# A change to a kernel

A Trainium2 kernel in raw Bass. Each change is traced through the code before it is run; then its result is given, and at the end why.

## The inputs

From the reference program:

~~~python
kernel_name = 'mk_decoder_preln_d1_seqx_r4_104d21'
~~~

The reference program's inputs, by name, type and shape:

~~~text
x: float32 [8, 512, 256]
ctx_1024: float32 [8, 512, 256]
mask_BxSxS2_ik1: int32 [8, 512, 512]
L0_attn_ln_g: float32 [256]
L0_attn_ln_b: float32 [256]
L0_attn_w_qkvb: float32 [256, 1024]
L0_attn_b_qkvb: float32 [1024]
L0_attn_w_out: float32 [256, 256]
L0_attn_b_out: float32 [256]
L0_xattn_gamma: float32 [256]
L0_xattn_beta: float32 [256]
L0_ffn_ln_g: float32 [256]
L0_ffn_ln_b: float32 [256]
L0_ffn_w1: float32 [1024, 256]
L0_ffn_w2: float32 [256, 1024]
~~~

## The kernel

This version passes the check below. Parts that the changes do not touch are left out, as marked.

~~~python
import math
from contextlib import ExitStack
import numpy as np
import concourse.bass as bass
from concourse import mybir
F32 = mybir.dt.float32
BF16 = mybir.dt.bfloat16
I32 = mybir.dt.int32
ALU = mybir.AluOpType
ACT = mybir.ActivationFunctionType
AX = mybir.AxisListType
P = 128
B, S, D = 8, 512, 256
NH, HD = 16, 16
NW = S // P
NT = B * NW
DC = D // P
FF = 1024
FC = FF // P
CT = 16
NCK = S // CT
CW = NH * CT
CONSTS = 16
SEED = float(0x5F3759DF)
# ... lines 25 to 37 left out
ORDER = [(0, 0), (0, 1), (0, 2), (1, 0), (1, 1), (1, 2), (0, 3), (1, 3)] + [(b, w) for b in range(2, B) for w in range(NW)]
# ... lines 39 to 62 left out
class Chain:
    def __init__(self, engine, sem):
        self.engine, self.sem, self.k = engine, sem, 0
    def issue(self, instruction):
        self.k += 1
        instruction.then_inc(self.sem, 1)
        return self.k
    def need(self, place):
        self.engine.wait_ge(self.sem, place)
    def __call__(self, instruction):
        self.need(self.issue(instruction))
    def restart(self):
        self.engine.sem_clear(self.sem)
        self.k = 0
def decoder(nc, x, ctx, mask, ln_g, ln_b, w_qkvb, b_qkvb, w_out, b_out, x_gamma, x_beta,
# ... lines 78 to 83 left out
    with ExitStack() as stack:
        def sb(name, shape, dt=F32):
            return stack.enter_context(nc.sbuf_tensor(name, shape, dt))
        def sem(name):
            return stack.enter_context(nc.semaphore(name))
# ... lines 89 to 119 left out
        def take(n):
            at[0] += n
            assert at[0] <= ARENA
            return arena[:, at[0] - n:at[0]]
        y = arena[:, ARENA - NT * D:ARENA].rearrange("p (n d) -> p n d", n=NT)
        xc = y
# ... lines 126 to 131 left out
        sq = take(CW)
        betas_at = at[0]
        beta = [take(CW) for _ in range(4)]
        attn = [take(NH * P) for _ in range(2)]
        PR = take(1920)
        third = at[0]
        G1, G2, G3, G4 = take(1024), take(512), take(512), take(128)
        prod = take(1024)
        red = take(128)
        assert at[0] - third >= NW * (D + S)
        sexp_flat, kexp_flat, wq_flat = take(NH * P), take(NH // 2 * P), take(DC * 4 * D)
        sexp = sexp_flat.rearrange("p (h n) -> p h n", h=NH)
        kexp = kexp_flat.rearrange("p (b n) -> p b n", b=NH // 2)
# ... lines 145 to 150 stand in the diff
            ctx_s.append(arena[:, c0:c0 + NW * D].rearrange("p (k n) -> p k n", k=NW))
            mask_s.append(arena[:, m0:m0 + NW * S].bitcast(I32).rearrange("p (w n) -> p w n", w=NW))
        ctxT = [wq_flat[:, k * DC * S:(k + 1) * DC * S].rearrange("p (c n) -> p c n", c=DC) for k in range(2)]
        logit = [PR[:, k * S:(k + 1) * S] for k in range(2)]
        nmax, psumr, rsum = ([PR[:, 2 * S + 4 * e + k:2 * S + 4 * e + k + 1] for k in range(4)] for e in range(3))
# ... lines 156 to 160 left out
        gT = take(NT * FF)
# ... lines 162 to 170 left out
        kq = [padded[:, 2 * k + 1, :] for k in range(4)]
# ... lines 172 to 174 left out
        qe = take_work(2 * CW).rearrange("p (f e t) -> p f e t", f=DC, e=2)
# ... lines 176 to 234 left out
        flag = few(2, I32)
        ps = [stack.enter_context(nc.psum_tensor(f"ps{k}", [P, 512], F32)) for k in range(4)]
        psG = stack.enter_context(nc.psum_tensor("psG", [P, 1024], F32))
        psX = stack.enter_context(nc.psum_tensor("psX", [P, 512], F32))
        psY = stack.enter_context(nc.psum_tensor("psY", [P, 512], F32))
        psT = [psG[:, 0:512], psG[:, 512:1024]]
        psO = [psX[:, 0:D], psY[:, 0:D]]
        tok_ps = [ps[3], psX, psY]
        psS, psR = ps[3], [psX, psY]
        (consts, dve, pool_own, tern_ready, tern_T, tern_out, abs_ready, abs_sum,
         stat_ready, biases_ready, factors_ready, rounded, bounded, x_sums) = [sem(n) for n in (
             "consts dve pool_own tern_ready tern_T tern_out abs_ready abs_sum "
             "stat_ready biases_ready factors_ready rounded bounded x_sums").split()]
# ... lines 248 to 256 stand in the diff
             "xn_ready xr_ready").split()]
        (s_mm, uT_mm, g1_mm, g2_mm, ret_mm, rn_T, att_mm, k_mm, q_mm, beta_mm, n_mm, o_mm, w_mm, xn_T) = [
            sem(n) for n in ("s_mm uT_mm g1_mm g2_mm ret_mm rn_T att_mm k_mm q_mm beta_mm n_mm o_mm w_mm "
                             "xn_T").split()]
        att_masked, xb_ready, seeded, half_masked, pool_chain = (sem(n) for n in "att_masked xb_ready seeded half_masked pool_chain".split())
        ctx_in = [sem(f"ctx_in{k}") for k in range(4)]
        (ctx_T, ctxT_ready, q_ready, q_T, qT_ready, logit_mm, logit_ready, prob_ready,
         prob_T, probT_ready, pv_ready, y_ready) = [sem(n) for n in (
             "ctx_T ctxT_ready q_ready q_T qT_ready logit_mm logit_ready prob_ready "
             "prob_T probT_ready pv_ready y_ready").split()]
        (hq_ready, hq_T, hqT_ready, up_mm, act_own, gabs,
         gr_ready, gc_ready, ga_ready, gd_ready, down_mm, out_ready, stored) = [sem(n) for n in (
             "hq_ready hq_T hqT_ready up_mm act_own gabs "
             "gr_ready gc_ready ga_ready gd_ready down_mm out_ready stored").split()]
        yn_ready, hr_ready, tok_mm, picked, cand_ready = [sem(n) for n in "yn_ready hr_ready tok_mm picked cand_ready".split()]
        (means_known, squares_known, q_known, yn_known, hn_known, hn_ready, xbeta_ready, y_scaled, x2_ready, h_scaled,
         h_ready, h_last, habs_ready, cand_taken) = [sem(n) for n in (
             "means_known squares_known q_known yn_known hn_known hn_ready xbeta_ready y_scaled x2_ready h_scaled "
             "h_ready h_last habs_ready cand_taken").split()]
        found = sem("found")
        part = [sem(f"part{k}") for k in range(2)]
        whole = [sem(f"whole{k}") for k in range(2)]
        slow_part = [sem(f"slow_part{k}") for k in range(2)]
        slow_whole = [sem(f"slow_whole{k}") for k in range(2)]
        slow_own = [sem(f"slow_own{k}") for k in range(2)]
        scale_ready = [sem(f"scale_ready{k}") for k in range(2)]
# ... lines 283 to 299 left out
        def load_x(engine, k, b):
            first, last = X_GROUPS[k]
            rows = x[b:b + 1, first * CT:last * CT, :].rearrange("a (n t) d -> t (a n) d", t=CT)
            engine.dma_start(xc[b * CT:(b + 1) * CT, first:last, :], rows).then_inc(x_in[k], 16)
        @block.sync
        def _(sp):
            for b in range(B // 2):
                load_x(sp, 0, b)
            for c in range(DC):
                sp.dma_start(wq_s[:, c, :], w_qkvb[c * P:(c + 1) * P, :]).then_inc(w_in, 16)
            for b in range(B):
                load_x(sp, 1, b)
            sp.dma_start(wo_s, w_out.rearrange("(c p) n -> p c n", p=P)).then_inc(wo_in, 16)
            sp.dma_start(bb_s, everywhere(b_out)).then_inc(wo_in, 16)
            for b in range(B):
                load_x(sp, 2, b)
            sp.dma_start(wraw[0], w1.rearrange("(c p) n -> p c n", p=P)).then_inc(wraw_in, 16)
            sp.dma_start(wraw[1], w2.rearrange("(c p) n -> p c n", p=P)).then_inc(wraw_in, 16)
            def context(b):
                sp.dma_start(ctx_s[b % 4], ctx_v[:, b:b + 1].rearrange("p a k d -> p (a k) d")).then_inc(ctx_in[b % 4], 16)
                sp.dma_start(mask_s[b % 4], mask_v[:, b:b + 1].rearrange("p a w t -> p (a w) t")).then_inc(ctx_in[b % 4], 16)
            for j in range(NCK):
                w, c = j // 8, j % 8
                if j == 10:
                    sp.wait_ge(tern_ready, 8)
                    for b in range(2):
                        context(b)
                if j == NCK - 2:
                    sp.wait_ge(ret_mm, NCK)
                    for t, vec in ((xg_s, x_gamma), (xb_s, x_beta), (fg_s, f_g), (fb_s, f_b)):
                        sp.dma_start(t[:, :], everywhere(vec)).then_inc(const_in, 16)
                if j == NCK - 1:
                    sp.wait_ge(u_done, NCK)
                    context(2)
                sp.wait_ge(x_done, j + 1)
                for b in range(B):
                    sp.dma_start(xs[c * CT:(c + 1) * CT, w * B + b, :], xc[b * CT:(b + 1) * CT, j, :]).then_inc(xs_in[w], 16)
            sp.wait_ge(o_mm, NCK)
            context(3)
            for b in range(4, B):
                sp.wait_ge(pv_ready, LAST[b - 4] + 1)
                context(b)
            with sp.Fori(0, NW) as w:
                with sp.Fori(0, B) as b:
                    sp.wait_ge(out_ready, w * B + b + 1 + C)
                    sp.dma_start(out_v[:, bass.ds(w, 1), bass.ds(b, 1)].rearrange("p a c d -> p (a c) d"),
                                 xs[:, bass.ds(w * B + b, 1), :]).then_inc(stored, 16)
            sp.wait_ge(stored, 16 * NT)
        @block.gpsimd
        def _(pool):
            G = nc.gpsimd
            G.memset(ident[:, :], 0.0).then_inc(pool_own, 1)
            G.memset(block16[:, :], -1.0).then_inc(pool_own, 1)
            G.memset(ones[:, :], 1.0).then_inc(consts, 1)
            pool.wait_ge(pool_own, 2)
            blocks = block16[:, :].rearrange("p (h i) -> p h i", h=NH // DC)
            G.affine_select(out=blocks, in_=blocks, compare_op=ALU.is_ge, fill=0.0, base=0,
                            pattern=[[-HD, NH // DC], [0, HD]], channel_multiplier=1).then_inc(pool_own, 1)
            pool.wait_ge(pool_own, 3)
            G.affine_select(out=blocks, in_=blocks, compare_op=ALU.is_ge, fill=0.0, base=HD - 1,
                            pattern=[[HD, NH // DC], [0, HD]], channel_multiplier=-1).then_inc(consts, 1)
# ... lines 361 to 363 left out
            G.tensor_copy(ident_b[:, :], ident[:, :]).then_inc(consts, 1)
            G.memset(cbuf, 0.0).then_inc(consts, 1)
            for k in range(5):
                G.memset(padded[:, 2 * k, :], 0.0).then_inc(consts, 1)
            G.memset(kexp.rearrange("p b n -> p (b n)"), 0.0).then_inc(consts, 1)
            G.memset(sexp.rearrange("p h n -> p (h n)"), 0.0).then_inc(consts, 1)
            G.memset(ust.rearrange("p e n -> p (e n)"), 0.0).then_inc(consts, 1)
            G.memset(G3, 0.0).then_inc(consts, 1)
            pool.wait_ge(consts, 14)
            g3 = G3.rearrange("p (q t s) -> p q t s", t=2, s=4)
            for t in range(2):
                G.memset(g3[:, :, t, 2 + t], 1.0).then_inc(consts, 1)
            def mask_attention(j):
                pool.wait_ge(att_out, 4 * (j + 1))
                keys = attn[j % 2].rearrange("p (h t) -> p h t", h=NH)
                G.affine_select(out=keys, in_=keys, compare_op=ALU.is_ge, fill=0.0, base=0,
                                pattern=[[0, NH], [1, P]], channel_multiplier=-1).then_inc(half_masked, 1)
                pool.wait_ge(half_masked, j + 1)
                pairs = attn[j % 2].rearrange("p (h b t) -> p h b t", h=NH, t=CT)
                G.affine_select(out=pairs, in_=pairs, compare_op=ALU.is_ge, fill=0.0, base=0,
                                pattern=[[0, NH], [-CT, B], [0, CT]], channel_multiplier=1).then_inc(att_masked, 1)
            own = Chain(pool, pool_chain)
            def key_norms(m):
                pool.wait_ge(seeded, m + 1)
                ss, root, sqr = nrm
                for n in range(3):
                    own(G.tensor_tensor(sqr, root, root, ALU.mult))
                    own(G.tensor_tensor(sqr, sqr, ss, ALU.mult))
                    own(G.tensor_scalar(sqr, sqr, -0.5, 1.5, ALU.mult, ALU.add))
                    if n < 2:
                        own(G.tensor_tensor(root, root, sqr, ALU.mult))
# ... lines 395 to 400 stand in the diff
                G.tensor_scalar(t, t, ROUND + 1.0, ROUND - 1.0, ALU.min, ALU.max).then_inc(bounded, 1)
            for m in range(3):
                key_norms(m)
            pool.wait_ge(wo_in, 32)
            for j in range(NCK):
                pool.wait_ge(u_done, j + 1)
                pool.wait_ge(xr_ready, j + 1)
                G.tensor_tensor(xc[:, j, :], xc[:, j, :], bb_s, ALU.add).then_inc(xb_ready, 1)
# ... lines 409 to 414 stand in the diff
            def beta_added(n):
                b, w = ORDER[n]
                i = w * B + b
                pool.wait_ge(q_ready, n + 1)
                G.tensor_tensor(xs[:, i, :], xs[:, i, :], xb_s, ALU.add).then_inc(xbeta_ready, 1)
            def attended_added(n):
# ... lines 421 to 424 left out
                G.tensor_tensor(y[:, i, :], y[:, i, :], xg_s, ALU.mult).then_inc(y_scaled, 1)
                pool.wait_ge(y_scaled, n + 1)
                G.tensor_tensor(xs[:, i, :], xs[:, i, :], y[:, i, :], ALU.add).then_inc(x2_ready, 1)
            def hidden_scaled(n):
# ... lines 429 to 431 left out
                G.tensor_tensor(t, t, fg_s, ALU.mult).then_inc(h_scaled, 1)
                pool.wait_ge(h_scaled, n + 1)
                G.tensor_tensor(t, t, fb_s, ALU.add).then_inc(h_ready, 1)
# ... lines 435 to 443 left out
                for k in HIDDEN_AT.get(n, ()):
                    if k < ON_POOL:
                        hidden_scaled(k)
# ... lines 447 to 452 stand in the diff
                    rows = slice(32 * r, 32 * r + 32)
                    for e in range(2):
                        cols = slice(32 * r + HD * e, 32 * r + HD * e + HD)
                        last = A.activation(sexp[rows, :, cols],
                                            psS[rows, :].rearrange("p (h n) -> p h n", n=32)[:, :, HD * e:HD * e + HD],
                                            ACT.Copy, scale=nparity[rows, e:e + 1])
                last.then_inc(sexp_act, 1)
            def updates_out(j):
                act.wait_ge(u_done, j + 1)
                act.wait_ge(uT_mm, j)
                A.activation(upd.rearrange("p (h t) -> p h t", t=CT),
                             cbuf.rearrange("p (h s) -> p h s", s=48)[:, :, 0:CT], ACT.Copy).then_inc(upd_out, 1)
# ... lines 465 to 471 left out
            def keys_spread(j):
                act.wait_ge(kt_ready, j + 1)
                act.wait_ge(s_mm, j)
                for r in range(4):
                    rows = slice(32 * r, 32 * r + 32)
# ... lines 477 to 479 left out
            def attention_out(j, r):
                act.wait_ge(att_mm, 4 * j + r + 1)
                if r == 0 and j >= 1:
                    act.wait_ge(o_mm, j - 1)
                A.activation(attn[j % 2][:, r * 512:(r + 1) * 512], ps[(2, 0)[r % 2]][:, :], ACT.Copy).then_inc(att_out, 1)
            def keys(m):
                act.wait_ge(k_mm, m + 1)
                act.wait_ge(n_mm, m)
                for f in range(DC):
                    A.activation(kq[m % 4][:, f * P:(f + 1) * P], ps[1][:, f * P:(f + 1) * P], ACT.Identity,
                                 bias=bcol[:, DC + f:DC + f + 1])
                    last = A.activation(sq[:, f * P:(f + 1) * P], ps[1][:, f * P:(f + 1) * P], ACT.Square,
                                        bias=bcol[:, DC + f:DC + f + 1])
                last.then_inc(kraw_ready, 1)
            def outputs_turned(j):
                act.wait_ge(o_mm, j + 1)
# ... lines 496 to 501 stand in the diff
                    last = A.activation(kq[m % 4][:, CW + f * P:CW + (f + 1) * P], ps[2][:, f * P:(f + 1) * P], ACT.Identity,
                                        bias=bcol[:, f:f + 1])
                last.then_inc(dq_ready, 1)
            def betas(m):
                act.wait_ge(beta_mm, m + 1)
                for f in range(DC):
                    last = A.activation(beta[m % 4][:, f * P:(f + 1) * P], ps[0][:, f * P:(f + 1) * P], ACT.Sigmoid,
                                        bias=bcol[:, 3 * DC + f:3 * DC + f + 1])
                last.then_inc(beta_ready, 1)
            def scaled_by_feature(m):
                act.wait_ge(xn_T, m + 1)
                for c in range(DC):
                    last = A.activation(nT[m % 4][:, c, :], ps[0][:, c * P:(c + 1) * P], ACT.Identity,
                                        bias=lnb_s[:, c:c + 1], scale=lng_s[:, c:c + 1])
                last.then_inc(nT_ready, 1)
            def queries_by_parity(j):
                act.wait_ge(att_mm, 4 * j)
# ... lines 519 to 575 left out
            def weights_turned(q):
                act.wait_ge(tern_T, q + 1)
                if q < 2:
                    A.activation(w1t[:, q, :], ps[q][:, :].bitcast(BF16), ACT.Copy).then_inc(tern_out, 1)
                else:
                    A.activation(flat(w2t[:, 4 * (q - 2):4 * (q - 2) + 4, :]), psT[q - 2].bitcast(BF16), ACT.Copy).then_inc(tern_out, 1)
            def row_sums(i):
# ... lines 583 to 586 left out
                A.activation(scrap[i % 2], xs[:, i, :], ACT.Copy, accum_out=s1[:, i:i + 1]).then_inc(act_own, 1)
            def row_means(w):
                act.wait_ge(act_own, (w + 1) * B)
                A.activation(qs[:, w * B:(w + 1) * B], s1[:, w * B:(w + 1) * B], ACT.Copy, scale=-1.0 / D).then_inc(means_known, 1)
# ... lines 591 to 618 left out
            def context_whole(b, c):
                act.wait_ge(ctx_T, DC * b + c + 1)
                A.activation(ctxT[b][:, c, :], context_bank(b, c), ACT.Copy).then_inc(ctxT_ready, 1)
            def context_piece(b, p):
# ... lines 623 to 625 left out
                A.activation(ctxT[b % 2][:, p // 2, p % 2 * D:p % 2 * D + D], piece_bank, ACT.Copy).then_inc(ctxT_ready, 1)
# ... lines 627 to 634 left out
            def query_turned(n):
# ... lines 636 to 638 left out
                A.activation(flat(nT[n % 2][:, :, :]), query_bank(n), ACT.Copy, scale=-1.0 / math.sqrt(D)).then_inc(qT_ready, 1)
# ... lines 640 to 645 left out
            def probabilities_turned(n):
# ... lines 647 to 649 left out
                A.activation(probT[n % 2], ps[prob_bank(n)][:, :], ACT.Copy).then_inc(probT_ready, 1)
# ... lines 651 to 671 left out
            def exists(i):
                return 0 <= i < NCK
# ... lines 674 to 684 left out
            scaled_by_feature(0)
            normed_x(1)
            act.wait_ge(bias_in, 128)
            for m in range(3):
                queries(m)
                betas(m)
                keys(m)
                scaled_by_feature(m + 1)
                normed_x(m + 2)
            act.wait_ge(biases_ready, 1)
            act.wait_ge(consts, CONSTS)
# ... lines 696 to 702 stand in the diff
                    queries_by_parity(j)
                    if j < NCK - 1:
                        keys_spread(j)
                if exists(j - 1):
                    updates_turned(j - 1)
                if j == NCK:
# ... lines 709 to 712 left out
                if exists(j):
                    attention_out(j, 0)
                    attention_out(j, 1)
                if exists(m + 2):
                    normed_x(m + 2)
                if exists(j):
# ... lines 719 to 721 left out
                if exists(j):
                    early_work(j)
                    early_stats(j)
                if exists(j - 1):
                    outputs_turned(j - 1)
                if exists(m):
# ... lines 728 to 733 stand in the diff
                    query(0)
                    query(1)
                    context_whole(0, 0)
# ... lines 737 to 764 left out
            def quantised(i):
# ... lines 766 to 768 left out
                A.activation(hq[i % 2][:, :], absb[i % 2][:, :], ACT.Copy, bias=-ROUND).then_inc(hq_ready, 1)
            def turned(i):
# ... lines 771 to 773 left out
                A.activation(hqT[i % 2][:, :], psT[i % 2].bitcast(BF16), ACT.Copy).then_inc(hqT_ready, 1)
            def gelu(i, f):
                n = i * FC + f
                act.wait_ge(up_mm, n + 1)
                A.activation(gT[:, n * 512:(n + 1) * 512], ps[n % 3][:, :], ACT.Gelu, scale=deq[:, 0:1]).then_inc(gabs, 1)
# ... lines 779 to 794 left out
            def scaled(u):
# ... lines 796 to 804 left out
            scaled(0)
            scaled(1)
            for u in range(NT):
                if u + 2 < NT:
                    scaled(u + 2)
# ... lines 810 to 812 left out
        def _(v):
            V = nc.vector
            own = Chain(v, dve)
# ... lines 816 to 823 stand in the diff
                    own(V.tensor_tensor(m, dst, dst, ALU.mult))
                    own(V.scalar_tensor_tensor(m, m, -0.5, t, ALU.mult, ALU.mult))
                    own(V.scalar_tensor_tensor(dst, m, 1.5, dst, ALU.add, ALU.mult))
            def input_factors(n0, n1, total, gain, squares):
                t, f, m = (ap[:, :, n0:n1] for ap in (variances, factors, newton))
                for e, (by, floor) in enumerate(((1.0, LN_EPS), (1.0 + LN_EPS, LN_EPS * LN_EPS))):
                    own.issue(V.tensor_scalar(t[:, e, :], squares, by / D, floor, ALU.mult, ALU.add))
# ... lines 831 to 833 left out
                own.issue(V.scalar_tensor_tensor(sh, total, gain, rs, ALU.mult, ALU.mult))
                own.issue(V.scalar_tensor_tensor(mu, total, gain, both, ALU.mult, ALU.mult))
                V.tensor_scalar(rs, rs, 1.0, None, ALU.add).then_inc(stat_ready, 1)
                own.need(own.k)
            def input_stats(n0, n1):
# ... lines 839 to 842 left out
                total, apart, squares = (T[k][:, n0:n1] for k in range(3))
                own.issue(V.tensor_tensor(total, a, b, ALU.add))
                apart_known = own.issue(V.tensor_tensor(apart, a, b, ALU.subtract))
                own.issue(V.tensor_tensor(squares, c, e, ALU.add))
                own.need(apart_known)
                own(V.tensor_tensor(apart, apart, apart, ALU.mult))
                own(V.scalar_tensor_tensor(squares, apart, 0.25 * D, squares, ALU.mult, ALU.add))
                input_factors(n0, n1, total, -0.5, squares)
            def ternary_factors():
                v.wait_ge(abs_sum, 1)
                own(V.tensor_reduce(wsum[:, :], ps[1][:, 32:40].rearrange("p (k n) -> p k n", k=2), AX.X, ALU.add))
                own(V.tensor_scalar(gam[:, :], wsum[:, :], 1.0 / (FF * D), 1e-5, ALU.mult, ALU.add))
                V.reciprocal(rgam[:, :], gam[:, :]).then_inc(factors_ready, 1)
            C16 = cbuf.rearrange("p (h s) -> p h s", s=48)[:, :, 0:CT]
            g1 = G1.rearrange("p (h t s) -> p h t s", t=8, s=8)
# ... lines 858 to 863 stand in the diff
                for t in range(1, CT):
                    if t % 4 == 3:
                        continue
                    if t % 2:
                        own(V.tensor_tensor(red[:, 0:NH], g4h[:, :, t // 2], C16[:, :, t - 1], ALU.mult))
                        own(V.tensor_tensor(C16[:, :, t], C16[:, :, t], red[:, 0:NH], ALU.add))
                    elif t % 4 == 2:
                        a = t // 4
                        part = prod[:, 0:NH * 8].rearrange("p (h t s) -> p h t s", t=2, s=4)
                        own(V.tensor_tensor(part, g3h[:, :, a].rearrange("p h (t s) -> p h t s", s=4),
                                            C16[:, :, 4 * a:4 * a + 4].rearrange("p h (a s) -> p h a s", a=1).broadcast_to([P, NH, 2, 4]),
                                            ALU.mult))
                        last = V.tensor_reduce(C16[:, :, t:t + 2], part, AX.X, ALU.add)
                        if t == CT - 2:
                            last.then_inc(u_done, 1)
                            v.wait_ge(u_done, j + 1)
# ... lines 880 to 893 left out
            def keys_normed(m):
                v.wait_ge(rn_T, m + 1)
                key = kq[m % 4][:, 0:CW]
                V.tensor_tensor(key, key, turned_norms_bank(m)[:, 0:CW], ALU.mult).then_inc(k_ready, 1)
            def updates_turned(j):
                v.wait_ge(s_mm, j)
                V.transpose(utm, cbuf.rearrange("p (b s) -> p b s", s=96)[:, :, 0:64]).then_inc(ut_ready, 1)
            def over_s(ap, n):
# ... lines 902 to 925 stand in the diff
                                    G4.rearrange("p (q a b) -> p q a b", a=2, b=1)[:, :, 1].broadcast_to([P, NH * 4, 2]), ALU.mult))
# ... lines 927 to 944 stand in the diff
                for r in range(2):
                    rows = slice(32 * r, 32 * r + 32)
                    last = V.tensor_tensor(sexp[rows, :, 32 * r:32 * r + 32], psS[rows, :].rearrange("p (h n) -> p h n", n=32),
                                           block16[rows, 32 * r:32 * r + 32].rearrange("p (a n) -> p a n", a=1).broadcast_to([32, NH, 32]),
                                           ALU.mult)
                last.then_inc(sexp_dve, 1)
            def key_norms(m):
# ... lines 952 to 962 stand in the diff
                V.transpose(kt, kq[m % 4][:, 0:CW]).then_inc(kt_ready, 1)
            def start_chunk(m):
                v.wait_ge(ret_mm, m + 1)
                v.wait_ge(upd_out, m)
                for f in range(DC):
                    heads = slice(f * B, (f + 1) * B)
                    last = V.scalar_tensor_tensor(C16[:, heads],
                                                  psR[m % 2][:, :].rearrange("p (h k t) -> p h k t", k=2, t=CT)[:, heads, 0],
                                                  bcol[:, 2 * DC + f:2 * DC + f + 1],
                                                  beta[m % 4].rearrange("p (h t) -> p h t", t=CT)[:, heads], ALU.add, ALU.mult)
                last.then_inc(c_ready, 1)
                v.wait_ge(c_ready, m + 1)
            def x_added(j):
                v.wait_ge(w_mm, j + 1)
                v.wait_ge(xb_ready, j + 1)
                V.tensor_tensor(xc[:, j, :], xc[:, j, :], ps[2][:, 0:D], ALU.add).then_inc(x_done, 1)
            def early_norms():
                v.wait_ge(squares_known, 3 * B)
                n = 3 * B
                own(V.tensor_scalar(T[0][:, 0:n], s2[:, 0:n], 1.0 / D, LN_EPS, ALU.mult, ALU.add))
                rsqrt(qr[:, 0:n], T[0][:, 0:n], T[3][:, 0:n])
                V.tensor_tensor(qs[:, 0:n], qs[:, 0:n], qr[:, 0:n], ALU.mult).then_inc(q_known, 1)
# ... lines 985 to 1061 left out
            def exists(i):
                return 0 <= i < NCK
# ... lines 1064 to 1072 left out
            v.wait_ge(bias_in, 16 * 4 * DC)
            key_norms(0)
            keys_normed(0)
# ... lines 1076 to 1084 stand in the diff
                    solve(0, {4: ((keys_normed, 1), (far_products, 1), (key_norms, 2)), 12: ((keys_normed, 2),)})
                elif exists(j):
                    solve(j, {4: ((keys_normed, j + 2),)} if exists(j + 2) else {})
                if exists(j) and j < NCK - 1:
# ... lines 1089 to 1103 stand in the diff
                if exists(j + 1):
                    state(j + 1)
                if exists(j + 3):
                    key_norms(j + 3)
# ... lines 1108 to 1114 stand in the diff
                    near_products(j + 2)
                if exists(j + 1):
                    if j == 2:
                        v.wait_ge(x_sums, 3 * 17)
                        input_factors(8, NCK, mean[:, 8:NCK], 1.0, rstd[:, 8:NCK])
                    if j + 1 == NCK - 1:
# ... lines 1121 to 1386 left out
        def _(pe):
            M = nc.tensor
            def ternary_sums():
                pe.wait_ge(abs_ready, 8)
                pe.wait_ge(kraw_ready, 9)
                M.matmul(ps[1][:, 32:40], ones[:, :], wabs[:, :], start=True, stop=True).then_inc(abs_sum, 1)
# ... lines 1393 to 1402 left out
            def state(j):
                pe.wait_ge(ut_ready, j + 1)
# ... lines 1405 to 1409 left out
            def updates_turned(j):
                pe.wait_ge(upd_out, j + 1)
                pe.wait_ge(att_out, 4 * (j + 1))
                pe.wait_ge(beta_ready, min(j + 4, NCK))
                pe.wait_ge(nT_ready, min(j + 5, NCK))
                for f in range(DC):
                    last = M.transpose(ps[0][:, f * P:(f + 1) * P], upd[:, f * P:(f + 1) * P], ident[:, :])
                last.then_inc(uT_mm, 1)
            def near_gram(m):
                pe.wait_ge(prod2, m + 1)
                pe.wait_ge(pre1, m + 1)
                M.matmul(psG[:, 0:512], block16[:, :], PR[:, 1024:1536], start=True, stop=True)
                M.matmul(psG[:, 512:896], block16[:, :], PR[:, 1536:1920], start=True, stop=True).then_inc(g2_mm, 1)
# ... lines 1423 to 1428 stand in the diff
                pe.wait_ge(sexp_dve, m)
                pe.wait_ge(sexp_act, m)
                pe.wait_ge(k_ready, m + 1)
                pe.wait_ge(dq_ready, m + 1)
                rows = kq[m % 4].rearrange("p (k h t) -> p h k t", k=2, t=CT)
                into = psR[m % 2][:, :].rearrange("p (h k t) -> p h k t", k=2, t=CT)
                for h in range(NH):
                    last = M.matmul(into[:, h], sexp[:, h, :], rows[:, h], start=False, stop=True, skip_group_check=True)
                last.then_inc(ret_mm, 1)
            def norms_turned(m):
                pe.wait_ge(rn_ready, m + 1)
                pe.wait_ge(k_ready, m)
                if m == 8:
                    pe.wait_ge(factors_ready, 1)
# ... lines 1443 to 1462 stand in the diff
                    for c in range(DC):
                        last = M.matmul(out[:, f * P:(f + 1) * P], wq_s[:, c, first:first + P], nT[m % 4][:, c, :],
                                        start=c == 0, stop=c == DC - 1)
                last.then_inc(sem, 1)
            def queries(m):
                pe.wait_ge(dq_ready, m)
                pe.wait_ge(nT_ready, m + 1)
                project(ps[2], m, 0, q_mm)
            def betas(m):
                project(ps[0], m, 3, beta_mm)
            def keys(m):
                pe.wait_ge(seeded, m)
                if m >= 3:
                    pe.wait_ge(k_ready, m)
# ... lines 1477 to 1492 left out
            def outputs(j):
# ... lines 1494 to 1496 left out
                for r in range(4):
                    for f in range(DC):
                        for e in range(2):
                            at_ = r * 512 + (2 * f + e) * P
                            cols = slice(f * P + 32 * r, f * P + 32 * r + 32)
                            last = M.matmul(into[32 * r:32 * r + 32, f, 1], ust[:, e, cols],
# ... lines 1503 to 1505 left out
            def mixed(j, m):
                if m < NCK:
                    pe.wait_ge(dq_ready, m + 1)
# ... lines 1509 to 1515 stand in the diff
            def turn(m):
                pe.wait_ge(xn_ready, m + 1)
                pe.wait_ge(beta_ready, m)
                for c in range(DC):
                    last = M.transpose(ps[0][:, c * P:(c + 1) * P], xn[m % 2][:, c * P:(c + 1) * P], ident[:, :])
                last.then_inc(xn_T, 1)
            def context_whole(b, c):
# ... lines 1523 to 1530 stand in the diff
            def context_piece(b, p):
                pe.wait_ge(ctx_in[b % 4], 32 * (b // 4 + 1))
                pe.wait_ge(ctxT_ready, PIECES[b] + p)
                for u in range(2):
                    last = M.transpose(piece_bank[:, u * P:(u + 1) * P],
                                       ctx_s[b % 4][:, p % 2 * 2 + u, p // 2 * P:(p // 2 + 1) * P], ident[:, :])
                last.then_inc(ctx_T, 1)
            def query(n):
# ... lines 1539 to 1541 left out
                for c in range(DC):
                    last = M.transpose(query_bank(n)[:, c * P:(c + 1) * P], xn[n % 2][:, c * P:(c + 1) * P], ident[:, :])
                last.then_inc(q_T, 1)
            def logits(n):
                b, _ = ORDER[n]
                pe.wait_ge(ctxT_ready, PIECES[b + 1])
                pe.wait_ge(qT_ready, n + 1)
                if n == 0:
                    pe.wait_ge(k_ready, NCK)
                elif n == 2:
                    pe.wait_ge(ust_ready, NCK)
                elif n >= 3:
                    pe.wait_ge(logit_ready, n - 2)
                for c in range(DC):
                    last = M.matmul(logit_bank(n), nT[n % 2][:, c, :], ctxT[b % 2][:, c, :], start=c == 0, stop=c == DC - 1)
                last.then_inc(logit_mm, 1)
            def probabilities(n):
                pe.wait_ge(prob_ready, n + 1)
                if n == 1:
                    pe.wait_ge(x_done, NCK)
                elif n >= 2:
                    pe.wait_ge(probT_ready, n - 1)
                for u in range(NW):
                    last = M.transpose(ps[prob_bank(n)][:, u * P:(u + 1) * P], prob[n % 2][:, u * P:(u + 1) * P], ident[:, :])
                last.then_inc(prob_T, 1)
            def attend(n):
                b, _ = ORDER[n]
# ... lines 1569 to 1571 left out
                for u in range(NW):
                    last = M.matmul(psO[n % 2], probT[n % 2][:, u * P:(u + 1) * P], ctx_s[b % 4][:, u, :],
                                    start=u == 0, stop=u == NW - 1)
                last.then_inc(pv_ready, 1)
            def exists(i):
                return 0 <= i < NCK
# ... lines 1578 to 1604 left out
            for j in range(NCK + 1):
                m = j + 3
                if exists(j - 1):
                    if j - 1 < NCK - 1:
                        state(j - 1)
                if j >= 1 and exists(j):
                    near_gram(j)
                    retrieval(j)
                if exists(j - 1):
                    updates_turned(j - 1)
                if j == NCK:
                    logits(1)
                    query(2)
                    context_whole(1, 0)
                    context_whole(1, 1)
# ... lines 1620 to 1627 stand in the diff
                        norms_turned(j + 2)
                if exists(j - 1):
                    outputs(j - 1)
                if exists(m):
                    pe.wait_ge(att_out, 4 * j + 3)
                    queries(m)
                    pe.wait_ge(att_out, 4 * j + 4)
                    betas(m)
                    keys(m)
                if exists(j - 1):
                    mixed(j - 1, m)
                if exists(j + 1):
                    if exists(j - 1):
                        pe.wait_ge(oT_ready, j)
                        pe.wait_ge(c_ready, j)
# ... lines 1643 to 1670 left out
            def combine(part_s, whole_s):
                with pe.Fori(0, BITS + 1) as r:
                    pe.wait_ge(part_s, r + 1)
                    M.matmul(psX[:, 0:1], ones[:, :], acc2[:, 0:1], start=True, stop=True).then_inc(whole_s, 1)
# ... lines 1675 to 1679 left out
                M.matmul(psX[:, 0:2], ones[0:1, :], row2b[0:1, :], start=True, stop=True).then_inc(whole_s, 1)
            def quantile(k):
                pe.wait_ge(part[k], 1)
                M.matmul(psX[:, 0:1], ones[:, :], acc2[:, 0:1], start=True, stop=True).then_inc(whole[k], 1)
                pe.wait_ge(part[k], 1 + EDGES)
                M.matmul(psX[:, 0:EDGES], ones[:, :], counts, start=True, stop=True).then_inc(whole[k], 1)
                for r in range(ROUNDS[k]):
                    pe.wait_ge(part[k], 4 + EDGES + 3 * r)
                    M.matmul(psX[:, 0:3], ones_b, shares[:, 0:3], start=True, stop=True).then_inc(whole[k], 1)
# ... lines 1689 to 1695 left out
                M.matmul(psX[:, 0:len(columns)], ones[0:1, :], row3[0:1, 0:len(columns)], start=True, stop=True).then_inc(whole[k], 1)
# ... lines 1697 to 1721 left out
            def up_by_token(i, f):
                n, r, half = i * FC + f, f // 2, f % 2
# ... lines 1724 to 1770 left out
~~~

## The check

Each version is built for the chip and then run in the instruction-level simulator with its race detector on. The run must end, and the outputs must be finite and agree with the reference within bounds. A version can fail by a data race, a semaphore race, a deadlock, NaN or inf, wrong values, a read of memory that it has not written, or a refusal by the build. The simulator fills memory that was never written with NaN and refuses most reads of bytes that still belong to an earlier tile.

## Change 1, to the kernel above

~~~diff
--- before.py
+++ after.py
@@ -145,6 +145,8 @@
         wq_s = wq_flat.rearrange("p (c n) -> p c n", c=DC)
         bb_s = take(D)
         block16 = take(P)
+        kb = take(CW)
+        mixed_out = [take(D) for _ in range(2)]
         nT += [take(D).rearrange("p (c t) -> p c t", c=DC) for _ in range(2)]
         assert at[0] <= ARENA - NT * D, at[0]
         for c0, m0 in ((third, third + NW * D), (betas_at, betas_at + 4 * CW + NH * P)):
@@ -248,9 +250,9 @@
         w_in, ln_in, bias_in, wo_in, wraw_in, const_in = (sem(n) for n in "w_in ln_in bias_in wo_in wraw_in const_in".split())
         x_in = [sem(f"x_in{k}") for k in range(len(X_GROUPS))]
         xs_in = [sem(f"xs_in{k}") for k in range(4)]
-        (u_done, ut_ready, pre1, pre2, prod1, prod2, sexp_dve, kt_ready, rn_ready, k_ready, c_ready, x_done) = [
-            sem(n) for n in ("u_done ut_ready pre1 pre2 prod1 prod2 sexp_dve kt_ready rn_ready k_ready c_ready "
-                             "x_done").split()]
+        (u_done, ut_ready, pre1, pre2, pre3, prod1, prod2, sexp_dve, kt_ready, rn_ready, k_ready, c_ready, x_done, wo_out) = [
+            sem(n) for n in ("u_done ut_ready pre1 pre2 pre3 prod1 prod2 sexp_dve kt_ready rn_ready k_ready c_ready "
+                             "x_done wo_out").split()]
         (sexp_act, upd_out, ust_ready, kexp_ready, att_out, kraw_ready, oT_ready, dq_ready, beta_ready, nT_ready, qe_ready,
          xn_ready, xr_ready) = [sem(n) for n in (
              "sexp_act upd_out ust_ready kexp_ready att_out kraw_ready oT_ready dq_ready beta_ready nT_ready qe_ready "
@@ -395,6 +397,10 @@
                 pool.wait_ge(rn_T, m)
                 wide = [t.rearrange("p (h a) -> p h a", a=1).broadcast_to([P, NH, HD]) for t in (sqr, root)]
                 G.tensor_tensor(rn_wide.rearrange("p (h d) -> p h d", d=HD), wide[0], wide[1], ALU.mult).then_inc(rn_ready, 1)
+            def x_added(j):
+                pool.wait_ge(wo_out, j + 1)
+                pool.wait_ge(xb_ready, j + 1)
+                G.tensor_tensor(xc[:, j, :], xc[:, j, :], mixed_out[j % 2], ALU.add).then_inc(x_done, 1)
             def bounded_weights(p):
                 pool.wait_ge(rounded, p + 1)
                 t = wraw_piece(p)
@@ -409,6 +415,8 @@
                 mask_attention(j)
                 if j + 3 < NCK:
                     key_norms(j + 3)
+                if j >= 1:
+                    x_added(j - 1)
                 if j in (6, 7):
                     for p in range(4 * (j - 6), 4 * (j - 6) + 4):
                         bounded_weights(p)
@@ -447,6 +455,13 @@
         @block.scalar
         def _(act):
             A = nc.scalar
+            def far_out(m):
+                act.wait_ge(g1_mm, 2 * (m + 1))
+                act.wait_ge(u_done, m)
+                A.activation(G1, psG[:, :], ACT.Copy).then_inc(pre1, 1)
+            def near_out(m):
+                act.wait_ge(g2_mm, m + 1)
+                A.activation(G2, psG[:, 0:512], ACT.Copy).then_inc(pre2, 1)
             def state(j):
                 act.wait_ge(s_mm, j)
                 for r in range(2, 4):
@@ -496,6 +511,11 @@
                 act.wait_ge(w_mm, j)
                 A.activation(oT.rearrange("p (h t) -> p h t", t=CT),
                              psR[j % 2][:, :].rearrange("p (h k t) -> p h k t", k=2, t=CT)[:, :, 1], ACT.Copy, scale=-1.0).then_inc(oT_ready, 1)
+            def mixed_copied(j):
+                act.wait_ge(w_mm, j + 1)
+                if j >= 2:
+                    act.wait_ge(x_done, j - 1)
+                A.activation(mixed_out[j % 2], ps[2][:, 0:D], ACT.Copy).then_inc(wo_out, 1)
             def queries(m):
                 act.wait_ge(q_mm, m + 1)
                 for f in range(DC):
@@ -696,7 +716,9 @@
             for j in range(NCK + 1):
                 m = j + 3
                 if j >= 1 and exists(j):
+                    far_out(j)
                     state(j)
+                    near_out(j)
                 if exists(j - 1):
                     updates_out(j - 1)
                 if exists(j):
@@ -728,6 +750,8 @@
                     queries(m)
                     betas(m)
                     keys(m)
+                if exists(j - 1) and j < NCK:
+                    mixed_copied(j - 1)
                 if exists(m + 1):
                     scaled_by_feature(m + 1)
                 if j == NCK - 1:
@@ -816,8 +840,7 @@
             v.sem_inc(out_ready, C)
             T = [t[:, 0:NT] for t in tmp]
             def seed(dst, t):
-                own(V.tensor_scalar(dst.bitcast(I32), t.bitcast(I32), 1, None, ALU.logical_shift_right))
-                own(V.tensor_scalar(dst.bitcast(I32), dst.bitcast(I32), -1.0, SEED, ALU.mult, ALU.add))
+                own(V.tensor_scalar(dst.bitcast(I32), t.bitcast(I32), -0.5, SEED, ALU.mult, ALU.add))
             def rsqrt(dst, t, m):
                 seed(dst, t)
                 for _ in range(3):
@@ -858,6 +881,8 @@
             g2 = G2.rearrange("p (q t s) -> p q t s", t=4, s=4)
             g3 = G3.rearrange("p (q t s) -> p q t s", t=2, s=4)
             def solve(j, between):
+                v.wait_ge(pre1, j + 1)
+                v.wait_ge(pre2, j + 1)
                 g2h = G2.rearrange("p (h a n) -> p h a n", a=2, n=16)
                 g3h = G3.rearrange("p (h a n) -> p h a n", a=4, n=8)
                 g4h = G4.rearrange("p (h a) -> p h a", a=8)
@@ -902,24 +927,12 @@
                 return ap.rearrange("p q (t a) -> p q t a", a=1).broadcast_to([P, ap.shape[1], ap.shape[2], n])
             def over_t(ap, n):
                 return ap.rearrange("p q (a s) -> p q a s", a=1).broadcast_to([P, ap.shape[1], n, ap.shape[2]])
-            def scale_far(m):
-                v.wait_ge(g1_mm, 2 * (m + 1))
-                v.wait_ge(beta_ready, m + 1)
-                bt = beta[m % 4].rearrange("p (q t) -> p q t", t=16)[:, :, 8:16]
-                V.tensor_tensor(g1, psG[:, :].rearrange("p (h t s) -> p h t s", t=8, s=8), over_s(bt, 8),
-                                ALU.mult).then_inc(pre1, 1)
-            def scale_near(m):
+            def near_out(m):
                 v.wait_ge(g2_mm, m + 1)
-                bt = beta[m % 4]
-                V.tensor_tensor(g2, psG[:, 0:512].rearrange("p (q t s) -> p q t s", t=4, s=4),
-                                over_s(bt.rearrange("p (q t) -> p q t", t=8)[:, :, 4:8], 4), ALU.mult)
-                V.tensor_tensor(g3[:, :, :, 0:2], psG[:, 512:768].rearrange("p (q t s) -> p q t s", t=2, s=2),
-                                over_s(bt.rearrange("p (q t) -> p q t", t=4)[:, :, 2:4], 2), ALU.mult)
-                own.issue(V.tensor_tensor(G4, psG[:, 768:896], bt.rearrange("p (q t) -> p q t", t=2)[:, :, 1], ALU.mult))
-                odd = "p (q a) -> p q a"
-                V.tensor_tensor(g3[:, :, 1, 2], psG[:, 768:896].rearrange(odd, a=2)[:, :, 1],
-                                bt.rearrange("p (q t) -> p q t", t=4)[:, :, 3], ALU.mult).then_inc(pre2, 1)
-                v.wait_ge(pre2, m + 1)
+                V.tensor_copy(g3[:, :, :, 0:2], psG[:, 512:768].rearrange("p (q t s) -> p q t s", t=2, s=2))
+                own.issue(V.tensor_copy(G4, psG[:, 768:896]))
+                V.tensor_copy(g3[:, :, 1, 2], psG[:, 768:896].rearrange("p (q a) -> p q a", a=2)[:, :, 1]).then_inc(pre3, 1)
+                v.wait_ge(pre3, m + 1)
                 own.need(own.k)
                 folded = red[:, 0:2 * NH * 4].rearrange("p (q s) -> p q s", s=2)
                 own(V.tensor_tensor(folded, g3[:, :, 0, 0:2],
@@ -927,18 +940,20 @@
                 own.issue(V.tensor_tensor(g3[:, :, 1, 0:2], g3[:, :, 1, 0:2], folded, ALU.add))
             def far_products(m):
                 v.wait_ge(k_ready, m + 1)
+                v.wait_ge(beta_ready, m + 1)
                 v.wait_ge(g1_mm, 2 * m)
-                key = kq[m % 4][:, 0:CW].rearrange("p (q t) -> p q t", t=16)
+                own(V.tensor_tensor(kb, kq[m % 4][:, 0:CW], beta[m % 4], ALU.mult))
+                key, scaled = (t.rearrange("p (q t) -> p q t", t=16) for t in (kq[m % 4][:, 0:CW], kb))
                 V.tensor_tensor(PR[:, 0:1024].rearrange("p (q t s) -> p q t s", t=8, s=8),
-                                over_s(key[:, :, 8:16], 8), over_t(key[:, :, 0:8], 8), ALU.mult).then_inc(prod1, 1)
+                                over_s(scaled[:, :, 8:16], 8), over_t(key[:, :, 0:8], 8), ALU.mult).then_inc(prod1, 1)
             def near_products(m):
                 v.wait_ge(g2_mm, m)
                 for n, first in ((4, 1024), (2, 1536)):
-                    key = kq[m % 4][:, 0:CW].rearrange("p (q t) -> p q t", t=2 * n)
+                    key, scaled = (t.rearrange("p (q t) -> p q t", t=2 * n) for t in (kq[m % 4][:, 0:CW], kb))
                     V.tensor_tensor(PR[:, first:first + 16 * 8 * n].rearrange("p (q t s) -> p q t s", t=n, s=n),
-                                    over_s(key[:, :, n:2 * n], n), over_t(key[:, :, 0:n], n), ALU.mult)
-                key = kq[m % 4][:, 0:CW].rearrange("p (q t) -> p q t", t=2)
-                V.tensor_tensor(PR[:, 1792:1920], key[:, :, 1], key[:, :, 0], ALU.mult).then_inc(prod2, 1)
+                                    over_s(scaled[:, :, n:2 * n], n), over_t(key[:, :, 0:n], n), ALU.mult)
+                key, scaled = (t.rearrange("p (q t) -> p q t", t=2) for t in (kq[m % 4][:, 0:CW], kb))
+                V.tensor_tensor(PR[:, 1792:1920], scaled[:, :, 1], key[:, :, 0], ALU.mult).then_inc(prod2, 1)
             def state(j):
                 v.wait_ge(s_mm, j)
                 v.wait_ge(ret_mm, j)
@@ -952,11 +967,10 @@
                 v.wait_ge(n_mm, m + 1)
                 v.wait_ge(rn_ready, m)
                 ss, root, _ = nrm
-                squares, half = ps[1][:, 0:NH], ps[1][:, NH:2 * NH]
+                squares = ps[1][:, 0:NH]
                 own(V.tensor_scalar(squares, squares, -1.0, NORM_EPS * NORM_EPS, ALU.mult, ALU.max))
                 own.issue(V.tensor_copy(ss, squares))
-                own(V.tensor_scalar(half.bitcast(I32), squares.bitcast(I32), 1, None, ALU.logical_shift_right))
-                own(V.tensor_scalar(root.bitcast(I32), half.bitcast(I32), -1.0, SEED, ALU.mult, ALU.add))
+                own(V.tensor_scalar(root.bitcast(I32), squares.bitcast(I32), -0.5, SEED, ALU.mult, ALU.add))
                 v.sem_inc(seeded, 1)
             def keys_turned(m):
                 v.wait_ge(kexp_ready, m)
@@ -1076,9 +1090,8 @@
             far_products(0)
             key_norms(1)
             near_products(0)
-            scale_far(0)
             keys_turned(0)
-            scale_near(0)
+            near_out(0)
             start_chunk(0)
             for j in range(NCK + 1):
                 if j == 0:
@@ -1089,15 +1102,13 @@
                     updates_turned(j)
                 if j == 0:
                     near_products(1)
-                if exists(j + 1):
-                    scale_far(j + 1)
                 if j == NCK:
                     masked(0)
                     masked(1)
                     least(0)
                     masked(2)
                     least(1)
-                if exists(j - 1):
+                if j == NCK:
                     x_added(j - 1)
                 if exists(j + 1) and j + 1 < NCK - 1:
                     keys_turned(j + 1)
@@ -1108,7 +1119,7 @@
                 if j == 5:
                     ternary_factors()
                 if exists(j + 1):
-                    scale_near(j + 1)
+                    near_out(j + 1)
                 if exists(j + 2):
                     far_products(j + 2)
                 if exists(j + 2):
@@ -1423,6 +1434,7 @@
             def far_gram(m, f):
                 pe.wait_ge(prod1, m + 1)
                 pe.wait_ge(pre2, m)
+                pe.wait_ge(pre3, m)
                 M.matmul(psG[:, f * 512:(f + 1) * 512], block16[:, :], PR[:, f * 512:(f + 1) * 512],
                          start=True, stop=True).then_inc(g1_mm, 1)
             def retrieval(m):
@@ -1443,20 +1455,21 @@
                 for f in range(DC):
                     last = M.transpose(turned_norms_bank(m)[:, f * P:(f + 1) * P], rn_wide[:, f * P:(f + 1) * P], ident[:, :])
                 last.then_inc(rn_T, 1)
-            def attention(j, r):
-                if r == 0:
+            def attention(j, pair):
+                if pair == 0:
                     pe.wait_ge(qe_ready, j + 1)
                     if j >= 1:
-                        pe.wait_ge(x_done, j - 1)
-                elif r == 1:
+                        pe.wait_ge(wo_out, j - 1)
                     pe.wait_ge(ust_ready, j)
                 else:
-                    pe.wait_ge(att_out, 4 * j + r - 1)
-                rows = slice(32 * r, 32 * r + 32)
+                    pe.wait_ge(att_out, 4 * j + 2)
                 for f in range(DC):
-                    last = M.matmul(ps[(2, 0)[r % 2]][:, f * 2 * P:(f + 1) * 2 * P], kq[j % 4][rows, f * P:(f + 1) * P],
-                                    qe[rows, f].rearrange("p e t -> p (e t)"), start=True, stop=True)
-                last.then_inc(att_mm, 1)
+                    for r in (2 * pair, 2 * pair + 1):
+                        rows = slice(32 * r, 32 * r + 32)
+                        last = M.matmul(ps[(2, 0)[r % 2]][:, f * 2 * P:(f + 1) * 2 * P], kq[j % 4][rows, f * P:(f + 1) * P],
+                                        qe[rows, f].rearrange("p e t -> p (e t)"), start=True, stop=True)
+                        if f == DC - 1:
+                            last.then_inc(att_mm, 1)
             def project(out, m, s, sem):
                 for f in range(DC):
                     first = s * D + f * P
@@ -1509,7 +1522,7 @@
                 else:
                     pe.wait_ge(att_out, min(4 * (j + 2), 4 * NCK))
                 pe.wait_ge(oT_ready, j + 1)
-                pe.wait_ge(x_done, j)
+                pe.wait_ge(wo_out, j)
                 for c in range(DC):
                     last = M.matmul(ps[2][:, 0:D], oT[:, c * P:(c + 1) * P], wo_s[:, c, :], start=c == 0, stop=c == DC - 1)
                 last.then_inc(w_mm, 1)
@@ -1523,8 +1536,9 @@
                 pe.wait_ge(ctx_in[b], 32)
                 if b == 0:
                     pe.wait_ge(pre2, NCK)
+                    pe.wait_ge(pre3, NCK)
                 else:
-                    pe.wait_ge(x_done, NCK - 1)
+                    pe.wait_ge(wo_out, NCK - 1)
                 for u in range(NW):
                     last = M.transpose(context_bank(b, c)[:, u * P:(u + 1) * P], ctx_s[b][:, u, c * P:(c + 1) * P], ident[:, :])
                 last.then_inc(ctx_T, 1)
@@ -1620,8 +1634,7 @@
                     pe.wait_ge(ctxT_ready, 4)
                 for f in range(2):
                     if exists(j):
-                        attention(j, 2 * f)
-                        attention(j, 2 * f + 1)
+                        attention(j, f)
                     if exists(j + 1):
                         far_gram(j + 1, f)
                     if f == 0 and exists(j + 2):
~~~

### Trace

1. Hunks in order.
 - Arena: `kb = take(CW)` (256 floats) and `mixed_out`, two of 256 floats, ahead of the last `nT` pair.
 - Semaphores: new `pre3` and `wo_out`.
 - Pool: `x_added(j)` adds `mixed_out[j % 2]` into `xc[:, j, :]` and increments `x_done`; called for j-1 in the chunk loop.
 - Scalar: `far_out` (psG to G1, `pre1`), `near_out` (psG[0:512] to G2, `pre2`), `mixed_copied` (ps[2] to `mixed_out`, `wo_out`), and their calls.
 - Vector: `seed` becomes one instruction; `solve` waits on `pre1` and `pre2`; `scale_far` goes; `scale_near` becomes `near_out` (G3, G4, `pre3`); the products use `kb`; `key_norms` loses the shift; `x_added` remains for j == NCK only.
 - Tensor: waits on `pre3`; `attention` is issued in pairs; some waits move from `x_done` to `wo_out`.

2. Space. The growth is 768 floats, 3072 bytes per partition, guarded by `assert at[0] <= ARENA - NT * D, at[0]`. ARENA and several takes are left out, so the total cannot be formed and this does not decide.

3. Seed. One `tensor_scalar` multiplies the integer bits by -0.5 and adds SEED. The Trainium skill's Vector engine page says compute is fp32 with integers converted. The former second instruction already rounded in fp32, so the result moves by a few low-order steps of the bit pattern, and the Newton rounds absorb that. For `key_norms`, `squares` is in ps[1] and is read as a 4-byte type; `root` is in SBUF. Operands are legal.

4. `kb`. `far_products(m)` writes it with `own(...)`, which waits for completion, and then reads it. `near_products(m)` reads it afterwards on the same engine. At the start the order is far_products(0), key_norms(1), near_products(0), so `kb` still holds chunk 0. far_products(1) sits inside `solve(0, ...)`, and near_products(1) follows solve(0). Chunk numbers agree. The write of `kb` for m+1 after the reads for m is also on one queue, with waits on other counts between. `beta_ready >= m + 1` guards the beta operand.

5. Attention pairs. Pair 0 writes ps[2] for r = 0 and ps[0] for r = 1; f = 0 and 1 cover columns 0:256 and 256:512. The increments fall at f = 1 for r = 0, then r = 1, so `att_mm` still counts 4j+1 and 4j+2 in order. Different row tiles write different banks within a pair. Pair 1 waits `att_out >= 4 * j + 2`, when both banks have been copied. The waits suffice.

6. `mixed_out`. `mixed_copied(j)` waits `w_mm >= j + 1` and, from j = 2, `x_done >= j - 1`, so pool's add for j-2 is finished before the slot is rewritten. Pool waits `wo_out >= j + 1`. The last chunk: `if exists(j - 1) and j < NCK` copies 0..14, and the vector engine adds chunk 15 at j == NCK with `xb_ready >= 16` and `w_mm >= 16`. Pool adds 0..14 through `if j >= 1: x_added(j - 1)` if that loop is over NCK. `wo_out` reaches 15, and the largest printed wait on it is NCK - 1 = 15. The counts match.

7. `pre1`, first trip. Previously the vector engine ran `scale_far(0)` before the loop, which took `pre1` to 1. That line is removed, and the remaining prologue is `keys_turned(0)`, `near_out(0)`, `start_chunk(0)`. The question is who does chunk 0 now. `pre1` is incremented only by the scalar `far_out`. The diff adds one call to it:
 `if j >= 1 and exists(j): far_out(j)`.
 With j = 0 the condition is false. Any unprinted scalar line is unchanged, and the name `far_out` did not exist before, so no such line can call it. The first call is therefore far_out(1).

8. What far_out(1) needs. It waits `g1_mm >= 4` and `u_done >= 1`. `u_done` reaches 1 only by `last.then_inc(u_done, 1)` at t == CT - 2 = 14 inside `solve(0)`. solve(0) now begins with `v.wait_ge(pre1, j + 1)`, that is `pre1 >= 1`. So solve(0) needs far_out(1), and far_out(1) needs solve(0). Neither can move.

9. The same is true of `pre2`. The scalar `near_out` is called in that same branch, first with m = 1, after far_out(1) and state(1) on the scalar queue. solve(0) waits `pre2 >= 1`. The vector-side `near_out(0)` increments `pre3`, not `pre2`, so it does not help.

10. The tensor queue supports this. `near_gram(0)` waits `pe.wait_ge(pre1, m + 1)`, which is `pre1 >= 1`. Its call for m = 0 is in a left-out part, but `near_gram(j)` in the loop is under `j >= 1`, and the vector `near_out(0)` waits `g2_mm >= 1`. If the tensor engine issues near_gram(0) before the loop, it stops there, and the vector engine stops earlier still, in near_out(0). If it did not, step 8 still holds. Either stop leaves `pre1` at 0.

11. Possible escapes. A wait might be met by another increment: no other printed instruction increments `pre1`, `pre2` or `u_done`, and hidden ones would have to be unchanged code that already overcounted while chunk 0 was counted by `scale_far(0)` and `scale_near(0)`; near_gram(m) and far_gram(m) use exact counts. A middle trip, j = 7, would need `pre1 = 8`, yet calls 1..7 give only 7, so the counter is one behind throughout. The final `pe.wait_ge(pre2, NCK)` needs 16, while calls for 1..15 give 15. The missing chunk 0 call is confirmed three ways.

12. Other new accesses. Vector `near_out(m)` reads psG banks while scalar `near_out` reads psG[:, 0:512]; the vector reads are in 512:896, the other bank, so reads of one bank by two engines do not meet. For chunk 0, G1 and G2 are never written before solve would read them, but the wait blocks that read.

13. Weighing. The cycle at chunk 0 is certain on every schedule and comes in the prologue or in the first solve, before any output. The unformed space total is the only earlier risk, and it is small. No race is seen before the stall. The forecast is a run that stops with the vector, scalar and tensor engines waiting on one another.

Verdict before the run: it deadlocks (chance of passing: 3 in 100).

### Result

The version deadlocked.

~~~text
DeadlockException: Deadlock detected!
simulate(): machine quiescent with 29 timeline(s) still parked — deadlock:
  core 0 I-10694: parked on SemWait { wait: SyncWait { sync_type: semaphore, id: 129, ant_name: Some("pre1"), wait_mode: sem_ge_imm, wait_value: Some(1), wait_reg: None }, receive_overhead_ns: 29 }
  core 0 I-1987: parked on SemWait { wait: SyncWait { sync_type: semaphore, id: 167, ant_name: Some("xn_T"), wait_mode: sem_ge_imm, wait_value: Some(4), wait_reg: None }, receive_overhead_ns: 8 }
  core 0 I-509: parked on SemWait { wait: SyncWait { sync_type: semaphore, id: 170, ant_name: Some("seeded"), wait_mode: sem_ge_imm, wait_value: Some(3), wait_reg: None }, receive_overhead_ns: 35 }
[cut]
~~~

## Trying a fix

Steps 7 to 10 found it: `pre1` at 1 parks `near_gram(0)`. The message's `xn_T` at 4 holds scalar at `scaled_by_feature(3)`, so chunk 0's copies belong before that. Separately, vector's last `x_done` increment is unordered after pool's fifteenth, so it needs a wait.

~~~diff
--- before.py
+++ after.py
@@ -710,4 +710,7 @@
                 betas(m)
                 keys(m)
+                if m == 2:
+                    far_out(0)
+                    near_out(0)
                 scaled_by_feature(m + 1)
                 normed_x(m + 2)
@@ -990,4 +993,5 @@
                 v.wait_ge(w_mm, j + 1)
                 v.wait_ge(xb_ready, j + 1)
+                v.wait_ge(x_done, j)
                 V.tensor_tensor(xc[:, j, :], xc[:, j, :], ps[2][:, 0:D], ALU.add).then_inc(x_done, 1)
             def early_norms():
~~~

After `keys(2)`, `far_out(0)` frees `near_gram(0)`, `near_out(0)` follows, and `pre1` and `pre2` reach 16. The wait for 15 on `x_done` asks only for pool's additions, which need nothing later from vector. The remaining risk lies in left-out lines: the tensor prologue, hidden waits on `x_done`, and later uses of the arena. A race that the stall hid is possible, but the printed counts agree, so a pass is more likely. Chance of passing: 77 in 100.

The patched version passed the check.

The run confirms the pair: no stall, no race reported, outputs within bounds; a chip did not run it. Both copies for chunk 0 are supplied, so the deadlock is cured with the change kept. The same two calls just before the chunk loop would come too late. No run tested the wait on `x_done` alone, so its need is argued, not proven. It gives up any overlap of vector's last addition with pool's last one. The numbers given before the run are wrong: `NCK` is `S // CT`, 512 // 16 = 32. So `pre1` and `pre2` reach 32, the added wait is for 31 on `x_done`, pool makes 31 increments of it, for chunks 0 to 30, and vector makes the one for chunk 31. The argument is the same with these numbers.

## Why change 1 failed

The deciding rule comes from the code: a wait needs an increment that does not itself depend on that wait. Before the change, `scale_far(0)` and `scale_near(0)` stood in the vector prologue and gave it. A chip would hang too; the Trainium skill's page on debugging hangs names unsatisfiable semaphore waits as a cause.

The added wait rests on another rule: an increment that a `wait_ge` does not count is safe when ordered after the wait or after the increments counted. Before the change, vector made all increments of `x_done` in order.

The trace in hindsight. Step 7 decided it, and step 8 gives a true cycle, but the run stopped earlier, at the place that step 10 offers conditionally: `near_gram(0)`. Step 10 left the prologue call open, and the result settles it: the printed waits for `pre1` at 1 are those of `near_gram(0)` and `solve(0)`, and vector cannot reach `solve(0)` before `near_gram(0)` has raised `g2_mm`.

Steps 6 and 11 took `NCK` for 16, but it is 32. In step 6 the copies are for chunks 0 to 30, the vector engine adds chunk 31 after waits for 32, and `wo_out` reaches 31, which is also the largest printed wait on it. In step 11 the final wait on `pre2` needs 32, while the calls for 1 to 31 give 31. The counts of `wo_out` still match, and `pre2` is still one short.

Step 6 also checked how many increments `x_done` gets, not their order. Pool adds chunk 30 after its `xb_ready` increment for chunk 31. No printed line orders that add before the vector increment for chunk 31, so the sync queue's `x_done >= 31` could be met by either. The deadlock came before that point. The patched version orders the two.

To carry over. When a producer moves from one engine's prologue and loop into another engine's loop, list its calls by chunk and check that chunk 0 is still produced before its first wait. When increments of one semaphore become split over two engines, check their order as well as their number.
